# A change to a kernel

A Trainium2 kernel in Tile for eight cores. Each change is traced through the code before it is run; then its result is given, and at the end why.

## The inputs

From the reference program:

~~~python
kernel_name = 'mk_adaln_ffn_d1_seqx_r4_e3c43f'
~~~

The reference program's inputs, by name, type and shape, before any split over the cores:

~~~text
x: bfloat16 [16, 256, 512]
cond_2048: bfloat16 [16, 512]
L0_cond_W_emb: bfloat16 [512, 1024]
L0_cond_b_emb: bfloat16 [1024]
L0_cond_g_norm: bfloat16 [512]
L0_cond_W_qkv: bfloat16 [512, 1536]
L0_cond_g_q: bfloat16 [32]
L0_cond_g_k: bfloat16 [32]
L0_cond_W_out: bfloat16 [512, 512]
L0_ffn_w_fc: bfloat16 [2048, 512]
L0_ffn_w_proj: bfloat16 [512, 2048]
~~~

## The kernel

This version passes the check below.

~~~python
import ml_dtypes
import numpy as np
from concourse import mybir
import concourse.bass as bass
from concourse.libnrt import ArmIdentity
from concourse.kernels.custom_comms.operand import get_peer_info
BF = mybir.dt.bfloat16
F32 = mybir.dt.float32
ALU = mybir.AluOpType
ACT = mybir.ActivationFunctionType
AX = mybir.AxisListType
ALL8 = ("core_a", "core_b", "hbm")
GROUPS = [list(range(8))]
EPS = 1e-6
LOGIT_SAFE = 64.0
CLIP = (128.0 - 1e-6) / 128.0
def input_shard_spec():
    return {
        "x": (ALL8, None, None),
        "cond_2048": (ALL8, None),
        "L0_ffn_w_fc": (ALL8, None),
        "L0_ffn_w_proj": (None, ALL8),
    }
def kernel(tc, ins, outs):
    nc = tc.nc
    x_d, cond_d = ins["x"], ins["cond_2048"]
    wemb_d, bemb_d, gn_d = ins["L0_cond_W_emb"], ins["L0_cond_b_emb"], ins["L0_cond_g_norm"]
    wqkv_d, gq_d, gk_d, wout_d = ins["L0_cond_W_qkv"], ins["L0_cond_g_q"], ins["L0_cond_g_k"], ins["L0_cond_W_out"]
    wfc_d, wproj_d = ins["L0_ffn_w_fc"], ins["L0_ffn_w_proj"]
    out_d = outs[0]
    const_np = np.zeros((128, 288), np.float32)
    const_np[:, 0:128] = np.eye(128)
    for p in range(128):
        const_np[p, 128 + p // 32] = 1.0 / 32
        for u in range(4):
            const_np[32 * u + p // 32, 160 + p] = 1.0
    const_d = nc.inline_tensor(const_np.astype(ml_dtypes.bfloat16), name="consts")
    def follow(later, earlier):
        tc.add_manual_dep(later.ins, earlier.ins.name, mybir.DependencyInfo(mybir.DependencyClass.NoSync, mybir.DependencyReason.DATA), reason="issue order")
    with tc.sbuf_pool(name="sb", bufs=1) as sb, tc.sbuf_pool(name="wk", bufs=2) as wk, tc.sbuf_pool(name="w1", bufs=1) as w1, tc.psum_pool(name="ps", bufs=2) as ps:
        with tc.manual_schedule(engines={mybir.EngineType.PE}):
            nc.scalar.preload_act_table_set("natural_log_exp_and_others")
            small = sb.tile([20, 128], BF, name="small")
            gsm = sb.tile([2, 128], BF, name="gsm")
            consts = sb.tile([128, 288], BF, name="consts_sb")
            xt = sb.tile([128, 4, 512], BF, name="xt")
            wemb = sb.tile([128, 4, 1024], BF, name="wemb", tag="early")
            wqkv = sb.tile([128, 4, 1536], BF, name="wqkv")
            wfp = sb.tile([128, 2, 1024], BF, name="wfp")
            wout = sb.tile([128, 4, 512], BF, name="wout")
            wemb_v = wemb_d[:, :].rearrange("(c p) n -> p c n", p=128)
            wqkv_v = wqkv_d[:, :].rearrange("(c p) n -> p c n", p=128)
            x_v = x_d[:, :, :].rearrange("b (t p) d -> p b t d", p=128)
            nc.scalar.dma_start(out=small[0:8, :], in_=cond_d[:, :].rearrange("b (c p) -> (b c) p", p=128))
            nc.scalar.dma_start(out=small[8:16, :], in_=bemb_d[:].rearrange("(c p) -> c p", p=128))
            nc.scalar.dma_start(out=small[16:20, :], in_=gn_d[:].rearrange("(c p) -> c p", p=128))
            nc.sync.dma_start(out=xt[:, 0:2, :], in_=x_v[:, 0])
            nc.sync.dma_start(out=consts[:, 0:128], in_=const_d[:, 0:128])
            nc.sync.dma_start(out=xt[:, 2:4, :], in_=x_v[:, 1])
            nc.sync.dma_start(out=wemb[:, 0:2, :], in_=wemb_v[:, 0:2, :])
            nc.sync.dma_start(out=wemb[:, 2:4, :], in_=wemb_v[:, 2:4, :])
            nc.sync.dma_start(out=gsm[0:1, :].rearrange("o (r d) -> o r d", r=4), in_=gq_d[:].unsqueeze(0).unsqueeze(0).broadcast_to((1, 4, 32)))
            nc.sync.dma_start(out=gsm[1:2, :].rearrange("o (r d) -> o r d", r=4), in_=gk_d[:].unsqueeze(0).unsqueeze(0).broadcast_to((1, 4, 32)))
            nc.sync.dma_start(out=wqkv[:, :, 0:256], in_=wqkv_v[:, :, 0:256])
            nc.sync.dma_start(out=wqkv[:, :, 512:768], in_=wqkv_v[:, :, 512:768])
            nc.sync.dma_start(out=consts[:, 128:288], in_=const_d[:, 128:288])
            nc.sync.dma_start(out=wfp[:, 0, :].rearrange("p (a b) -> p a b", a=2), in_=wfc_d[:, :].rearrange("(a p) d -> p a d", p=128))
            nc.sync.dma_start(out=wfp[:, 1, :].rearrange("p (a b) -> p a b", a=4), in_=wproj_d[:, :].rearrange("(a p) d -> p a d", p=128))
            for col, n in ((1024, 512), (256, 256), (768, 256)):
                nc.sync.dma_start(out=wqkv[:, :, col:col + n], in_=wqkv_v[:, :, col:col + n])
            nc.sync.dma_start(out=wout[:], in_=wout_d[:, :].rearrange("(c p) n -> p c n", p=128))
            ident = consts[:, 0:128]
            blk = consts[:, 128:160]
            sel = consts[:, 160:288]
            ones = sb.tile([128, 512], BF, name="ones")
            nc.vector.memset(ones[:], 1.0)
            onesf = sb.tile([128, 128], F32, name="onesf")
            nc.vector.memset(onesf[:], 1.0)
            epst = sb.tile([128, 1], F32, name="epst")
            nc.vector.memset(epst[:], EPS)
            halfn = sb.tile([128, 4], F32, name="halfn")
            nc.gpsimd.memset(halfn[:], -0.5)
            p_warm = ps.tile([128, 1024], F32, name="p_warm", tag="big")
            def warm(n, src):
                for _ in range(n):
                    nc.tensor.matmul(p_warm[:, 0:256], ones[:, 0:128], src[:, 0:256], start=True, stop=True)
            ssq = sb.tile([128, 4], F32, name="ssq")
            rx = sb.tile([128, 4], F32, name="rx")
            xs = sb.tile([128, 4, 512], BF, name="xs")
            for b in range(2):
                for t in (2 * b, 2 * b + 1):
                    junk = w1.tile([128, 512], BF, name="junk", tag="junk")
                    nc.scalar.activation(junk[:], xt[:, t, :], ACT.Square, accum_out=ssq[:, t:t + 1])
                bs = slice(2 * b, 2 * b + 2)
                nc.scalar.activation(rx[:, bs], ssq[:, bs], ACT.Ln, bias=epst[:], scale=1.0 / 512)
                nc.scalar.activation(rx[:, bs], rx[:, bs], ACT.Exp, scale=-0.5)
                for t in (2 * b, 2 * b + 1):
                    nc.vector.tensor_scalar(xs[:, t, :], xt[:, t, :], rx[:, t:t + 1], None, ALU.mult)
            warm(24, ones)
            p_small = ps.tile([128, 20], BF, name="p_small", tag="sm")
            nc.tensor.transpose(p_small[:], small[0:20, :], ident[0:20, 0:20])
            smT = sb.tile([128, 20], F32, name="smT")
            nc.vector.tensor_copy(smT[:], p_small[:])
            condT = sb.tile([128, 8], BF, name="condT")
            nc.vector.tensor_copy(condT[:], p_small[:, 0:8])
            xm = sb.tile([128, 4, 512], BF, name="xm")
            p_xs = []
            for b in range(2):
                p_x = ps.tile([128, 4, 256], BF, name="p_x", tag="mid")
                for c in range(4):
                    for t in range(2):
                        nc.tensor.transpose(p_x[:, c, t * 128:(t + 1) * 128], xs[:, 2 * b + t, c * 128:(c + 1) * 128], ident)
                p_xs.append(p_x)
            p_ss = ps.tile([128, 8, 2], F32, name="p_ss", tag="sm")
            for j in range(8):
                for c in range(4):
                    nc.tensor.matmul(p_ss[:, j, :], wemb[:, c, j * 128:(j + 1) * 128], condT[:].rearrange("p (b c) -> p c b", b=2)[:, c, :], start=(c == 0), stop=(c == 3))
            ss = sb.tile([128, 8, 2], F32, name="ss")
            nc.vector.tensor_tensor(ss[:], p_ss[:], smT[:, 8:16].unsqueeze(2).broadcast_to((128, 8, 2)), ALU.add)
            aa = sb.tile([128, 4, 2], F32, name="aa")
            nc.vector.scalar_tensor_tensor(aa[:], ss[:, 0:4, :], 1.0, smT[:, 16:20].unsqueeze(2).broadcast_to((128, 4, 2)), ALU.add, ALU.mult)
            warm(14, xs[:, 3, :])
            for b in range(2):
                bt = slice(b * 256, (b + 1) * 256)
                for c in range(4):
                    if c % 2 == 0 or (b, c) == (1, 3):
                        last_v = nc.vector.tensor_scalar(xm[:, c, bt], p_xs[b][:, c, :], aa[:, c, b:b + 1], ss[:, 4 + c, b:b + 1], ALU.mult, ALU.add)
                    else:
                        last_a = nc.scalar.activation(xm[:, c, bt], p_xs[b][:, c, :], ACT.Identity, scale=aa[:, c, b:b + 1], bias=ss[:, 4 + c, b:b + 1])
            p_g = ps.tile([128, 2], BF, name="p_g", tag="sm")
            nc.tensor.transpose(p_g[:], gsm[:], ident[0:2, 0:2])
            gT = sb.tile([128, 2], F32, name="gT")
            nc.vector.tensor_copy(gT[:], p_g[:])
            gqk = sb.tile([128, 1], F32, name="gqk")
            nc.vector.tensor_tensor(gqk[:], gT[:, 0:1], gT[:, 1:2], ALU.mult)
            gqkb = sb.tile([128, 1], BF, name="gqkb")
            nc.vector.tensor_copy(gqkb[:], gqk[:])
            p_gr = ps.tile([1, 128], F32, name="p_gr", tag="sm")
            nc.tensor.matmul(p_gr[:], gqkb[:], ident, start=True, stop=True)
            gmax = sb.tile([1, 1], F32, name="gmax")
            nc.vector.tensor_reduce(gmax[:], p_gr[:], AX.X, ALU.max, apply_absolute_value=True)
            flag = sb.tile([1, 1], mybir.dt.int32, name="flag")
            nc.vector.tensor_scalar(flag[:], gmax[:], LOGIT_SAFE / 32.0 ** 0.5, None, ALU.is_gt)
            asum = sb.tile([128, 2], F32, name="asum")
            allsum = sb.tile([1, 8, 2], F32, name="allsum")
            gam = sb.tile([128, 2], F32, name="gam")
            thr = sb.tile([128, 2], F32, name="thr")
            nthr = sb.tile([128, 2], F32, name="nthr")
            wT = sb.tile([128, 2, 1024], BF, name="wT")
            wall = sb.tile([128, 8, 2048], BF, name="wall")
            def w_sum():
                junkw = w1.tile([128, 1024], BF, name="junkw", tag="junk")
                follow(nc.vector.tensor_reduce(asum[:, 0:1], wfp[:, 0, :], AX.X, ALU.add, apply_absolute_value=True), last_v)
                follow(nc.scalar.activation(junkw[:], wfp[:, 1, :], ACT.Abs, accum_out=asum[:, 1:2]), last_a)
                p_as = ps.tile([128, 2], F32, name="p_as", tag="sm")
                nc.tensor.matmul(p_as[:], onesf[:], asum[:], start=True, stop=True)
                mysum = sb.tile([1, 2], F32, name="mysum")
                nc.vector.tensor_copy(mysum[:], p_as[0:1, :])
                with tc.collective(replica_groups=GROUPS, shared_outs=[allsum[:]], sems=1) as cc:
                    (recv,) = cc.sems
                    inc = cc.remote_dma_broadcast_einops(allsum[:], mysum[:], remote_sem=recv, repeat="R p f -> S p R f")
                    cc.wait_inc(recv, inc, acquire=[allsum[:]])
            def w_thr():
                p_gm = ps.tile([128, 8, 2], F32, name="p_gm", tag="sm")
                nc.tensor.matmul(p_gm[:].rearrange("p a b -> p (a b)"), onesf[0:1, :], allsum[:].rearrange("p a b -> p (a b)"), start=True, stop=True)
                gsum = sb.tile([128, 2], F32, name="gsum")
                nc.vector.tensor_reduce(gsum[:], p_gm[:].rearrange("p a b -> p b a"), AX.X, ALU.add)
                nc.vector.tensor_scalar(gam[:], gsum[:], 1.0 / (2048 * 512), None, ALU.mult)
                nc.vector.tensor_scalar(thr[:], gam[:], EPS, 0.5, ALU.add, ALU.mult)
                nc.vector.tensor_scalar(nthr[:], thr[:], -1.0, None, ALU.mult)
            def w_ternary(i):
                eng = nc.vector
                neg = wk.tile([128, 1024], BF, name="neg", tag="hc")
                eng.tensor_scalar(neg[:], wfp[:, i, :], nthr[:, i:i + 1], None, ALU.is_lt)
                pos = wk.tile([128, 1024], BF, name="pos", tag="hh")
                eng.tensor_scalar(pos[:], wfp[:, i, :], thr[:, i:i + 1], None, ALU.is_gt)
                return pos, neg
            def w_sub(pn):
                wtn = wk.tile([128, 1024], BF, name="wtn", tag="hT")
                nc.vector.tensor_tensor(wtn[:], pn[0][:], pn[1][:], ALU.subtract)
                return wtn
            def w_trans(i, wtn):
                p_w = ps.tile([128, 1024], BF, name="p_w", tag="mid")
                if i == 0:
                    for c in range(4):
                        for a in range(2):
                            nc.tensor.transpose(p_w[:, c * 256 + a * 128:c * 256 + (a + 1) * 128], wtn[:, a * 512 + c * 128:a * 512 + (c + 1) * 128], ident)
                    nc.vector.tensor_copy(wT[:, i, :], p_w[:])
                else:
                    for c in range(2):
                        for a in range(4):
                            nc.tensor.transpose(p_w[:, c * 512 + a * 128:c * 512 + (a + 1) * 128], wtn[:, a * 256 + c * 128:a * 256 + (c + 1) * 128], ident)
                    nc.vector.tensor_copy(wT[:, i, :], p_w[:])
            def w_send():
                with tc.collective(replica_groups=GROUPS, shared_outs=[wall[:]], sems=1) as cc:
                    (recv,) = cc.sems
                    inc = cc.remote_dma_broadcast_einops(wall[:], wT[:].rearrange("p a b -> p (a b)"), remote_sem=recv, repeat="R p f -> S p R f")
                    cc.wait_inc(recv, inc, acquire=[wall[:]])
            qT = sb.tile([128, 4, 512], BF, name="qT")
            kT = sb.tile([128, 4, 512], BF, name="kT")
            vt = sb.tile([128, 4, 512], BF, name="vt")
            oT = sb.tile([128, 4, 512], BF, name="oT")
            def emit_v(t, act=False):
                p_v = ps.tile([128, 512], F32, name="p_v", tag="mid")
                for c in range(4):
                    nc.tensor.matmul(p_v[:], xm[:, c, t * 128:(t + 1) * 128], wqkv[:, c, 1024:1536], start=(c == 0), stop=(c == 3))
                if act:
                    nc.scalar.copy(vt[:, t, :], p_v[:])
                else:
                    nc.vector.tensor_copy(vt[:, t, :], p_v[:])
            raws, rss = {}, {}
            pqs = {}
            def qk_a(g, parts=(0, 1)):
                if 0 in parts:
                    raws[g] = sb.tile([128, 2, 512], BF, name=f"raw{g}"), wk.tile([128, 2, 512], BF, name="sq")
                    pqs[g] = ps.tile([128, 2, 512], F32, name="p_q", tag="big")
                for i in parts:
                    col = i * 512 + g * 128
                    for c in range(4):
                        nc.tensor.matmul(pqs[g][:, i, :], wqkv[:, c, col:col + 128], xm[:, c, :], start=(c == 0), stop=(c == 3))
            def qk_r(g):
                rw, sq = raws[g]
                if g != 3:
                    nc.scalar.copy(rw[:], pqs[g][:])
                else:
                    nc.vector.tensor_copy(rw[:], pqs[g][:])
                nc.vector.tensor_tensor(sq[:], rw[:], rw[:], ALU.mult)
            def qk_m(gs):
                n = 64 * len(gs)
                p_ms = ps.tile([128, 512], F32, name="p_ms", tag="sm")
                for u in range(2 * len(gs)):
                    nc.tensor.matmul(p_ms[32 * u:32 * u + 32, :], blk, raws[gs[u // 2]][1][:, u % 2, :], start=True, stop=True, tile_position=(0, 32 * u))
                lnm = wk.tile([128, 512], F32, name="lnm", tag="h")
                nc.scalar.activation(lnm[0:n, :], p_ms[0:n, :], ACT.Ln, bias=epst[0:n, :])
                rs = wk.tile([128, 512], BF, name="rs")
                nc.scalar.activation(rs[0:n, :], lnm[0:n, :], ACT.Exp, scale=-0.5)
                for k, g in enumerate(gs):
                    rss[g] = rs, 2 * k
            def qk_b(g):
                rs, u0 = rss[g]
                pbs = [ps.tile([128, 512], F32, name="p_b", tag="mid") for i in range(2)]
                for i in range(2):
                    r = slice(32 * (u0 + i), 32 * (u0 + i) + 32)
                    nc.tensor.matmul(pbs[i][:], sel[r, :], rs[r, :], start=True, stop=True, tile_position=(32 * (u0 + i), 0))
                nc.vector.tensor_tensor(qT[:, g, :], raws[g][0][:, 0, :], pbs[0][:], ALU.mult)
                nc.vector.scalar_tensor_tensor(kT[:, g, :], raws[g][0][:, 1, :], gqk[:], pbs[1][:], ALU.mult, ALU.mult)
            live = {}
            def L(b, g, hps=(0, 1)):
                for hp in hps:
                    p_l = ps.tile([128, 2, 2, 256], F32, name="p_l", tag="big")
                    for kt in range(2):
                        k0 = b * 256 + kt * 128
                        for j2 in range(2):
                            j = hp * 2 + j2
                            r = slice(32 * j, 32 * j + 32)
                            nc.tensor.matmul(p_l[:, j2, kt, :], kT[r, g, k0:k0 + 128], qT[r, g, b * 256:(b + 1) * 256], start=True, stop=True, tile_position=(32 * j, 0))
                    pt = wk.tile([128, 2, 2, 256], BF, name=f"pt{hp}")
                    exp_ops.append(nc.scalar.activation(pt[:], p_l[:], ACT.Exp, scale=32.0 ** -0.5))
                    live.setdefault((b, g), []).append(pt)
            exp_ops = []
            def P(b, g, fill=0):
                pts = live.pop((b, g))
                p_o = ps.tile([128, 2, 256], F32, name="p_o", tag="sm")
                for _ in range(fill):
                    nc.tensor.matmul(p_o[:].rearrange("p a b -> p (a b)"), ident, ones[:], start=True, stop=True)
                for z in range(2):
                    for kt in range(2):
                        for j in range(4):
                            r = slice(32 * j, 32 * j + 32)
                            h = 4 * g + j
                            w = vt[:, 2 * b + kt, h * 32:(h + 1) * 32] if z == 0 else ones[:, 0:32]
                            nc.tensor.matmul(p_o[r, z, :], w, pts[j // 2][:, j % 2, kt, :], start=(kt == 0), stop=(kt == 1), tile_position=(0, 32 * j))
                rec = wk.tile([128, 256], F32, name="rec")
                if (b, g) in ((0, 2),):
                    nc.vector.reciprocal(rec[:], p_o[:, 1, :])
                else:
                    lns = wk.tile([128, 256], F32, name="lns")
                    nc.scalar.activation(lns[:], p_o[:, 1, :], ACT.Ln)
                    exp_ops.append(nc.scalar.activation(rec[:], lns[:], ACT.Exp, scale=-1.0))
                nc.vector.tensor_tensor(oT[:, g, b * 256:(b + 1) * 256], rec[:], p_o[:, 0, :], ALU.mult)
            qTf, kTf, oTf, vtf = (a[:].rearrange("p c n -> p (c n)") for a in (qT, kT, oT, vt))
            def attend_with_max():
                with tc.For_i(0, 2) as b, tc.For_i(0, 4) as g:
                    base = g * 512 + b * 256
                    qkh = w1.tile([32, 4, 2, 256], BF, name="qkh", tag="junk")
                    for j in range(4):
                        r = slice(32 * j, 32 * j + 32)
                        nc.scalar.copy(qkh[:, j, 0, :], qTf[r, bass.ds(base, 256)])
                        nc.vector.tensor_copy(qkh[:, j, 1, :], kTf[r, bass.ds(base, 256)])
                    vh = w1.tile([128, 2, 128], BF, name="vh", tag="junkm")
                    for kt in range(2):
                        nc.vector.tensor_copy(vh[:, kt, :], vtf[:, bass.ds(b * 1024 + g * 128 + kt * 512, 128)])
                    for qt in range(2):
                        p_ls = [ps.tile([128, 2, 256], F32, name="p_lm", tag="mid") for u in range(2)]
                        for j in range(4):
                            nc.tensor.matmul(p_ls[j // 2][:, j % 2, :], qkh[:, j, 0, qt * 128:(qt + 1) * 128], qkh[:, j, 1, :], start=True, stop=True)
                        mx = wk.tile([128, 3, 4], F32, name="mx")
                        for u in range(2):
                            nc.vector.tensor_reduce(mx[:, 0, 2 * u:2 * u + 2], p_ls[u][:], AX.X, ALU.max)
                        nc.vector.tensor_scalar(mx[:, 0, :], mx[:, 0, :], -(32.0 ** -0.5), None, ALU.mult)
                        pe = wk.tile([128, 4, 256], BF, name="pe", tag="pt0")
                        for j in range(4):
                            nc.scalar.activation(pe[:, j, :], p_ls[j // 2][:, j % 2, :], ACT.Exp, scale=32.0 ** -0.5, bias=mx[:, 0, j:j + 1], accum_out=mx[:, 1, j:j + 1])
                        nc.vector.reciprocal(mx[:, 2, :], mx[:, 1, :])
                        p_t = ps.tile([128, 8, 128], BF, name="p_tm", tag="mid")
                        for u in range(8):
                            nc.tensor.transpose(p_t[:, u, :], pe[:, u // 2, (u % 2) * 128:(u % 2 + 1) * 128], ident)
                        peT = wk.tile([128, 8, 128], BF, name="peT", tag="pt1")
                        nc.scalar.copy(peT[:], p_t[:])
                        p_o = ps.tile([128, 4, 32], F32, name="p_om", tag="sm")
                        for u in range(8):
                            nc.tensor.matmul(p_o[:, u // 2, :], peT[:, u, :], vh[:, u % 2, (u // 2) * 32:(u // 2 + 1) * 32], start=(u % 2 == 0), stop=(u % 2 == 1))
                        om = wk.tile([128, 4, 32], BF, name="om")
                        nc.vector.tensor_tensor(om[:], p_o[:], mx[:, 2, :].unsqueeze(2).broadcast_to((128, 4, 32)), ALU.mult)
                        p_ot = ps.tile([128, 128], BF, name="p_ot", tag="mid")
                        nc.tensor.transpose(p_ot[:], om[:].rearrange("p a b -> p (a b)"), ident)
                        nc.vector.tensor_copy(oTf[:, bass.ds(base + qt * 128, 128)], p_ot[:])
            xhT = sb.tile([128, 4, 512], BF, name="xhT")
            mv1 = sb.tile([128, 4, 2], F32, name="mv1")
            r1 = sb.tile([128, 4], F32, name="r1")
            s1 = sb.tile([128, 4], F32, name="s1")
            xhs = {}
            def rstd(out, var, scale, gamma):
                nc.gpsimd.tensor_scalar(out, var, scale, EPS, ALU.mult, ALU.add)
                nc.gpsimd.tensor_tensor(out, out, halfn[:, 0:1], ALU.pow)
                nc.gpsimd.tensor_tensor(out, out, gamma, ALU.mult)
            def absmax(ga):
                nc.vector.tensor_scalar(ga[:, 0:1], ga[:, 2:3], CLIP, ga[:, 3:4], ALU.mult, ALU.max)
                nc.vector.tensor_scalar(ga[:, 1:2], ga[:, 0:1], -1.0, None, ALU.mult)
            def emit_y(t):
                p_y = ps.tile([128, 512], F32, name="p_y", tag="mid")
                for c in range(4):
                    nc.tensor.matmul(p_y[:], oT[:, c, t * 128:(t + 1) * 128], wout[:, c, :], start=(c == 0), stop=False)
                for c in range(4):
                    nc.tensor.matmul(p_y[:, c * 128:(c + 1) * 128], oT[:, c, t * 128:(t + 1) * 128], ident, start=False, stop=(c == 3))
                st = wk.tile([128, 6], F32, name="st")
                nc.vector.bn_stats(st[:], p_y[:])
                nc.vector.bn_aggr(mv1[:, t, :], st[:])
                rstd(s1[:, t:t + 1], mv1[:, t, 1:2], 1.0, gam[:, 0:1])
                xc = wk.tile([128, 512], BF, name="xc")
                ga = wk.tile([128, 4], F32, name="ga")
                nc.vector.tensor_scalar(xc[:], p_y[:], mv1[:, t, 0:1], -1e30, ALU.subtract, ALU.max, accum_out=ga[:, 2:3])
                junkm = w1.tile([128, 512], BF, name="junkm", tag="junkm")
                nc.vector.tensor_scalar(junkm[:], xc[:], -CLIP, -1e30, ALU.mult, ALU.max, accum_out=ga[:, 3:4])
                absmax(ga)
                xh = wk.tile([128, 512], BF, name="xh")
                nc.vector.tensor_scalar(xh[:], xc[:], ga[:, 0:1], ga[:, 1:2], ALU.min, ALU.max)
                xhs[t] = xh
            def y_trans(t):
                p_t = ps.tile([128, 4, 128], BF, name="p_t", tag="mid")
                for c in range(4):
                    nc.tensor.transpose(p_t[:, c, :], xhs[t][:, c * 128:(c + 1) * 128], ident)
                nc.scalar.copy(xhT[:, :, t * 128:(t + 1) * 128], p_t[:])
            wfcv = wall[:, :, 0:1024].rearrange("p r (c o) -> p r c o", c=4)
            wprv = wall[:, :, 1024:2048].rearrange("p r (c o) -> p r c o", c=2)
            pieces = [(0, 0, 512), (1, 0, 512), (2, 0, 512), (3, 0, 256), (3, 256, 512)]
            gat = [sb.tile([128, 8, c1 - c0], BF, name=f"gat{k}", tag=("gat0", "gat1", "gat2", "early", "gat4")[k]) for k, (_, c0, c1) in enumerate(pieces)]
            res = sb.tile([128, 4, 512], BF, name="res")
            out_v = out_d[:, :, :].rearrange("(r b) (t p) d -> p b t r d", b=2, p=128)
            hst, hhs, hTs, pfs = {}, {}, {}, {}
            def fc(t, half):
                if half == 0:
                    hst[t] = wk.tile([128, 2, 1024], BF, name="h"), wk.tile([128, 2], F32, name="hs")
                h, hs = hst[t]
                p_h = ps.tile([128, 2, 512], F32, name="p_h", tag="big")
                for q in range(2):
                    r = (half * 2 + q) * 2
                    for c in range(4):
                        nc.tensor.matmul(p_h[:, q, :].rearrange("p (a b) -> p a b", a=2), xhT[:, c, t * 128:(t + 1) * 128], wfcv[:, r:r + 2, c, :], start=(c == 0), stop=(c == 3))
                gl = nc.scalar.activation(h[:, half, :], p_h[:].rearrange("p a b -> p (a b)"), ACT.Gelu, scale=s1[:, t:t + 1], accum_out=hs[:, half:half + 1])
                for e in exp_ops[-2:]:
                    follow(gl, e)
                if half == 0:
                    return
                m2 = wk.tile([128, 1], F32, name="m2")
                nc.vector.tensor_scalar(m2[:], hs[:, 0:1], hs[:, 1:2], 1.0 / 2048, ALU.add, ALU.mult)
                hc = wk.tile([128, 2048], BF, name="hc")
                ga = wk.tile([128, 4], F32, name="ga2")
                nc.vector.tensor_scalar(hc[:], h[:].rearrange("p a b -> p (a b)"), m2[:], -1e30, ALU.subtract, ALU.max, accum_out=ga[:, 2:3])
                junkm = w1.tile([128, 2048], BF, name="junkm2", tag="junkm")
                nc.vector.tensor_scalar(junkm[:], hc[:], -CLIP, -1e30, ALU.mult, ALU.max, accum_out=ga[:, 3:4])
                absmax(ga)
                hh = wk.tile([128, 2048], BF, name="hh")
                nc.vector.tensor_scalar(hh[:], hc[:], ga[:, 0:1], ga[:, 1:2], ALU.min, ALU.max)
                hhs[t] = hh, hc
            s2 = sb.tile([128, 4], F32, name="s2")
            def var(t):
                vs = wk.tile([128, 1], F32, name="vs")
                junk2 = w1.tile([128, 2048], BF, name="junk2", tag="junk")
                nc.scalar.activation(junk2[:], hhs[t][1][:], ACT.Square, accum_out=vs[:])
                rstd(s2[:, t:t + 1], vs[:], 1.0 / 2048, gam[:, 1:2])
            def T(t):
                hh = hhs[t][0]
                hTs[t] = hT = wk.tile([128, 16, 128], BF, name="hT")
                for q in range(2):
                    p_t = ps.tile([128, 8, 128], BF, name="p_t2", tag="mid")
                    for c in range(8):
                        nc.tensor.transpose(p_t[:, c, :], hh[:, (q * 8 + c) * 128:(q * 8 + c + 1) * 128], ident)
                    nc.scalar.copy(hT[:, q * 8:(q + 1) * 8, :], p_t[:])
            def proj(t, half):
                if half == 0:
                    pfs[t] = ps.tile([128, 512], F32, name="p_f", tag="sm")
                for c in range(8 * half, 8 * half + 8):
                    nc.tensor.matmul(pfs[t][:], hTs[t][:, c, :], wprv[:, c // 2, c % 2, :], start=(c == 0), stop=(c == 15))
                if half == 1:
                    finish(t, t, 0, 512)
            def proj_cols(t, k, c0, c1):
                pf = ps.tile([128, 512], F32, name="p_f", tag="sm")
                for c in range(16):
                    nc.tensor.matmul(pf[:, 0:c1 - c0], hTs[t][:, c, :], wprv[:, c // 2, c % 2, c0:c1], start=(c == 0), stop=(c == 15))
                pfs[t] = pf
                finish(t, k, c0, c1)
            def finish(t, k, c0, c1):
                nc.vector.scalar_tensor_tensor(res[:, t, c0:c1], pfs[t][:, 0:c1 - c0], s2[:, t:t + 1], xt[:, t, c0:c1], ALU.mult, ALU.add)
                cc = box[0]
                recv = cc.sems[k]
                for arm in tc.SwitchCoreId([mybir.EngineType.Pool, mybir.EngineType.SP], n=128):
                    rank = arm.logical % 8
                    base = arm.logical - rank
                    if rank == 0:
                        total = 0
                        for r in range(1, 8):
                            pr = get_peer_info(_pa_of(base + r), arm.pa)
                            total += bin(pr.peer_dma_mask).count("1")
                        cc.wait_entry_barrier(synchronizes=[gat[k][:]])
                        nc.sync.dma_start(out=out_v[:, t // 2, t % 2, 0, c0:c1], in_=res[:, t, c0:c1])
                        cc.wait_inc(recv, total, acquire=[gat[k][:, 1:8, :]])
                        nc.sync.dma_start(out=out_v[:, t // 2, t % 2, 1:8, c0:c1], in_=gat[k][:, 1:8, :])
                    else:
                        peer = get_peer_info(arm.pa, _pa_of(base))
                        cc.remote_dma(gat[k][:, rank, :], res[:, t, c0:c1], remote_sem=recv, pid=peer.peer_pid, routing_id=peer.peer_routing_id, dma_engine_mask=peer.peer_dma_mask)
            box = []
            qk_a(0)
            qk_r(0)
            w_sum()
            qk_a(1)
            qk_r(1)
            qk_m([0])
            qk_a(2)
            qk_b(0)
            qk_m([1])
            with tc.manual_schedule(engines={mybir.EngineType.Activation, mybir.EngineType.DVE}):
                qk_r(2)
                qk_a(3, (0,))
                L(0, 0, (0,))
                w_thr()
                qk_m([2])
                pn = w_ternary(0)
                qk_a(3, (1,))
                qk_r(3)
                wt0 = w_sub(pn)
                L(0, 0, (1,))
                emit_v(0, True)
                L(1, 0, (0,))
                emit_v(1)
                L(1, 0, (1,))
                qk_b(1)
                wt1 = w_sub(w_ternary(1))
                P(0, 0)
                qk_m([3])
                emit_v(2, True)
                L(0, 1, (0,))
                w_trans(0, wt0)
                emit_v(3, True)
                L(0, 1, (1,))
                w_trans(1, wt1)
                w_send()
                qk_b(2)
                P(1, 0)
                L(0, 2, (0,))
                qk_b(3)
                L(0, 2, (1,))
                P(0, 1, 1)
                L(0, 3)
                P(0, 2, 2)
                L(1, 1)
                P(0, 3, 2)
                unsafe = nc.values_load(flag[0:1, 0:1], min_val=0, max_val=1)
                L(1, 2)
                emit_y(0)
                P(1, 1, 2)
                L(1, 3)
                emit_y(1)
                P(1, 2, 2)
                P(1, 3, 2)
                y_trans(0)
                y_trans(1)
                with tc.If(unsafe == 1):
                    attend_with_max()
                    emit_y(0)
                    y_trans(0)
                    emit_y(1)
                    y_trans(1)
                nc.scalar.preload_act_table_set("gelu_and_others")
                fc(0, 0)
                emit_y(2)
                emit_y(3)
                fc(0, 1)
                fc(1, 0)
                y_trans(2)
                fc(1, 1)
                y_trans(3)
                with tc.collective(replica_groups=GROUPS, shared_outs=[g[:] for g in gat], sems=5) as cc:
                    box.append(cc)
                    fc(2, 0)
                    T(0)
                    var(0)
                    fc(2, 1)
                    T(1)
                    proj(0, 0)
                    proj(0, 1)
                    var(1)
                    fc(3, 0)
                    fc(3, 1)
                    T(2)
                    proj(1, 0)
                    proj(1, 1)
                    proj(2, 0)
                    var(2)
                    T(3)
                    proj(2, 1)
                    var(3)
                    proj_cols(3, 3, 0, 256)
                    proj_cols(3, 4, 256, 512)
_PA = {}
def _pa_of(logical):
    if not _PA:
        for k in range(128):
            a = ArmIdentity(k, n=128)
            _PA[a.logical] = a.pa
    return _PA[logical]
~~~

## The check

Each version is built for the chip and then run in the instruction-level simulator with its race detector on. The run must end, and the outputs must be finite and agree with the reference within bounds. A version can fail by a data race, a semaphore race, a deadlock, NaN or inf, wrong values, a read of memory that it has not written, or a refusal by the build. The simulator fills memory that was never written with NaN and refuses most reads of bytes that still belong to an earlier tile. Tile gives a tile its slot at its first write; tiles of one tag take their slots in the order in which the code first writes them, while other ready work may be reordered; a deadlock over slots is found when the kernel is built.

## Change 1, to the kernel above

~~~diff
--- before.py
+++ after.py
@@ -51,13 +51,13 @@
             wemb_v = wemb_d[:, :].rearrange("(c p) n -> p c n", p=128)
             wqkv_v = wqkv_d[:, :].rearrange("(c p) n -> p c n", p=128)
             x_v = x_d[:, :, :].rearrange("b (t p) d -> p b t d", p=128)
-            nc.scalar.dma_start(out=small[0:8, :], in_=cond_d[:, :].rearrange("b (c p) -> (b c) p", p=128))
-            nc.scalar.dma_start(out=small[8:16, :], in_=bemb_d[:].rearrange("(c p) -> c p", p=128))
-            nc.scalar.dma_start(out=small[16:20, :], in_=gn_d[:].rearrange("(c p) -> c p", p=128))
             nc.sync.dma_start(out=xt[:, 0:2, :], in_=x_v[:, 0])
-            nc.sync.dma_start(out=consts[:, 0:128], in_=const_d[:, 0:128])
             nc.sync.dma_start(out=xt[:, 2:4, :], in_=x_v[:, 1])
             nc.sync.dma_start(out=wemb[:, 0:2, :], in_=wemb_v[:, 0:2, :])
+            nc.sync.dma_start(out=consts[:, 0:128], in_=const_d[:, 0:128])
+            nc.sync.dma_start(out=small[0:8, :], in_=cond_d[:, :].rearrange("b (c p) -> (b c) p", p=128))
+            nc.sync.dma_start(out=small[8:16, :], in_=bemb_d[:].rearrange("(c p) -> c p", p=128))
+            nc.sync.dma_start(out=small[16:20, :], in_=gn_d[:].rearrange("(c p) -> c p", p=128))
             nc.sync.dma_start(out=wemb[:, 2:4, :], in_=wemb_v[:, 2:4, :])
             nc.sync.dma_start(out=gsm[0:1, :].rearrange("o (r d) -> o r d", r=4), in_=gq_d[:].unsqueeze(0).unsqueeze(0).broadcast_to((1, 4, 32)))
             nc.sync.dma_start(out=gsm[1:2, :].rearrange("o (r d) -> o r d", r=4), in_=gk_d[:].unsqueeze(0).unsqueeze(0).broadcast_to((1, 4, 32)))
@@ -133,14 +133,6 @@
             nc.vector.tensor_copy(gT[:], p_g[:])
             gqk = sb.tile([128, 1], F32, name="gqk")
             nc.vector.tensor_tensor(gqk[:], gT[:, 0:1], gT[:, 1:2], ALU.mult)
-            gqkb = sb.tile([128, 1], BF, name="gqkb")
-            nc.vector.tensor_copy(gqkb[:], gqk[:])
-            p_gr = ps.tile([1, 128], F32, name="p_gr", tag="sm")
-            nc.tensor.matmul(p_gr[:], gqkb[:], ident, start=True, stop=True)
-            gmax = sb.tile([1, 1], F32, name="gmax")
-            nc.vector.tensor_reduce(gmax[:], p_gr[:], AX.X, ALU.max, apply_absolute_value=True)
-            flag = sb.tile([1, 1], mybir.dt.int32, name="flag")
-            nc.vector.tensor_scalar(flag[:], gmax[:], LOGIT_SAFE / 32.0 ** 0.5, None, ALU.is_gt)
             asum = sb.tile([128, 2], F32, name="asum")
             allsum = sb.tile([1, 8, 2], F32, name="allsum")
             gam = sb.tile([128, 2], F32, name="gam")
@@ -244,6 +236,16 @@
                     nc.tensor.matmul(pbs[i][:], sel[r, :], rs[r, :], start=True, stop=True, tile_position=(32 * (u0 + i), 0))
                 nc.vector.tensor_tensor(qT[:, g, :], raws[g][0][:, 0, :], pbs[0][:], ALU.mult)
                 nc.vector.scalar_tensor_tensor(kT[:, g, :], raws[g][0][:, 1, :], gqk[:], pbs[1][:], ALU.mult, ALU.mult)
+            def logit_flag():
+                gqkb = sb.tile([128, 1], BF, name="gqkb")
+                nc.vector.tensor_copy(gqkb[:], gqk[:])
+                p_gr = ps.tile([1, 128], F32, name="p_gr", tag="sm")
+                nc.tensor.matmul(p_gr[:], gqkb[:], ident, start=True, stop=True)
+                gmax = sb.tile([1, 1], F32, name="gmax")
+                nc.vector.tensor_reduce(gmax[:], p_gr[:], AX.X, ALU.max, apply_absolute_value=True)
+                flag = sb.tile([1, 1], mybir.dt.int32, name="flag")
+                nc.vector.tensor_scalar(flag[:], gmax[:], LOGIT_SAFE / 32.0 ** 0.5, None, ALU.is_gt)
+                return flag
             live = {}
             def L(b, g, hps=(0, 1)):
                 for hp in hps:
@@ -353,8 +355,8 @@
                 nc.scalar.copy(xhT[:, :, t * 128:(t + 1) * 128], p_t[:])
             wfcv = wall[:, :, 0:1024].rearrange("p r (c o) -> p r c o", c=4)
             wprv = wall[:, :, 1024:2048].rearrange("p r (c o) -> p r c o", c=2)
-            pieces = [(0, 0, 512), (1, 0, 512), (2, 0, 512), (3, 0, 256), (3, 256, 512)]
-            gat = [sb.tile([128, 8, c1 - c0], BF, name=f"gat{k}", tag=("gat0", "gat1", "gat2", "early", "gat4")[k]) for k, (_, c0, c1) in enumerate(pieces)]
+            pieces = [(0, 0, 512), (1, 0, 512), (2, 0, 256), (2, 256, 512), (3, 0, 256), (3, 256, 512)]
+            gat = [sb.tile([128, 8, c1 - c0], BF, name=f"gat{k}", tag=("gat0", "gat1", "gat2", "gat3", "early", "gat5")[k]) for k, (_, c0, c1) in enumerate(pieces)]
             res = sb.tile([128, 4, 512], BF, name="res")
             out_v = out_d[:, :, :].rearrange("(r b) (t p) d -> p b t r d", b=2, p=128)
             hst, hhs, hTs, pfs = {}, {}, {}, {}
@@ -403,32 +405,40 @@
                 for c in range(8 * half, 8 * half + 8):
                     nc.tensor.matmul(pfs[t][:], hTs[t][:, c, :], wprv[:, c // 2, c % 2, :], start=(c == 0), stop=(c == 15))
                 if half == 1:
-                    finish(t, t, 0, 512)
-            def proj_cols(t, k, c0, c1):
+                    fold(t, 0, 512)
+                    ship([t])
+            def proj_cols(t, c0, c1):
                 pf = ps.tile([128, 512], F32, name="p_f", tag="sm")
                 for c in range(16):
                     nc.tensor.matmul(pf[:, 0:c1 - c0], hTs[t][:, c, :], wprv[:, c // 2, c % 2, c0:c1], start=(c == 0), stop=(c == 15))
                 pfs[t] = pf
-                finish(t, k, c0, c1)
-            def finish(t, k, c0, c1):
+                fold(t, c0, c1)
+            def fold(t, c0, c1):
                 nc.vector.scalar_tensor_tensor(res[:, t, c0:c1], pfs[t][:, 0:c1 - c0], s2[:, t:t + 1], xt[:, t, c0:c1], ALU.mult, ALU.add)
+            def ship(ks):
                 cc = box[0]
-                recv = cc.sems[k]
                 for arm in tc.SwitchCoreId([mybir.EngineType.Pool, mybir.EngineType.SP], n=128):
                     rank = arm.logical % 8
                     base = arm.logical - rank
-                    if rank == 0:
-                        total = 0
-                        for r in range(1, 8):
-                            pr = get_peer_info(_pa_of(base + r), arm.pa)
-                            total += bin(pr.peer_dma_mask).count("1")
-                        cc.wait_entry_barrier(synchronizes=[gat[k][:]])
-                        nc.sync.dma_start(out=out_v[:, t // 2, t % 2, 0, c0:c1], in_=res[:, t, c0:c1])
-                        cc.wait_inc(recv, total, acquire=[gat[k][:, 1:8, :]])
-                        nc.sync.dma_start(out=out_v[:, t // 2, t % 2, 1:8, c0:c1], in_=gat[k][:, 1:8, :])
-                    else:
-                        peer = get_peer_info(arm.pa, _pa_of(base))
-                        cc.remote_dma(gat[k][:, rank, :], res[:, t, c0:c1], remote_sem=recv, pid=peer.peer_pid, routing_id=peer.peer_routing_id, dma_engine_mask=peer.peer_dma_mask)
+                    peer = get_peer_info(arm.pa, _pa_of(base))
+                    for k in ks:
+                        t, c0, c1 = pieces[k]
+                        if rank == 0:
+                            total = 0
+                            for r in range(1, 8):
+                                pr = get_peer_info(_pa_of(base + r), arm.pa)
+                                total += bin(pr.peer_dma_mask).count("1")
+                            cc.wait_entry_barrier(synchronizes=[gat[k][:]])
+                            nc.sync.dma_start(out=out_v[:, t // 2, t % 2, 0, c0:c1], in_=res[:, t, c0:c1])
+                            cc.wait_inc(cc.sems[k], total, acquire=[gat[k][:, 1:8, :]])
+                            nc.sync.dma_start(out=out_v[:, t // 2, t % 2, 1:8, c0:c1], in_=gat[k][:, 1:8, :])
+                        else:
+                            local = cc.sems[6 + k - ks[0]] if len(ks) > 1 else None
+                            cc.remote_dma(gat[k][:, rank, :], res[:, t, c0:c1], remote_sem=cc.sems[k], local_sem=local, pid=peer.peer_pid, routing_id=peer.peer_routing_id, dma_engine_mask=peer.peer_dma_mask)
+                    if rank and len(ks) > 1:
+                        for k in ks:
+                            t, c0, c1 = pieces[k]
+                            cc.wait_inc(cc.sems[6 + k - ks[0]], bin(peer.peer_dma_mask).count("1"), acquire_for_writing=[res[:, t, c0:c1]], block_collective=True)
             box = []
             qk_a(0)
             qk_r(0)
@@ -471,6 +481,7 @@
                 qk_b(3)
                 L(0, 2, (1,))
                 P(0, 1, 1)
+                flag = logit_flag()
                 L(0, 3)
                 P(0, 2, 2)
                 L(1, 1)
@@ -500,7 +511,7 @@
                 y_trans(2)
                 fc(1, 1)
                 y_trans(3)
-                with tc.collective(replica_groups=GROUPS, shared_outs=[g[:] for g in gat], sems=5) as cc:
+                with tc.collective(replica_groups=GROUPS, shared_outs=[g[:] for g in gat], sems=10) as cc:
                     box.append(cc)
                     fc(2, 0)
                     T(0)
@@ -515,13 +526,14 @@
                     T(2)
                     proj(1, 0)
                     proj(1, 1)
-                    proj(2, 0)
+                    proj_cols(2, 0, 256)
                     var(2)
                     T(3)
-                    proj(2, 1)
+                    proj_cols(2, 256, 512)
                     var(3)
-                    proj_cols(3, 3, 0, 256)
-                    proj_cols(3, 4, 256, 512)
+                    proj_cols(3, 0, 256)
+                    proj_cols(3, 256, 512)
+                    ship([2, 3, 4, 5])
 _PA = {}
 def _pa_of(logical):
     if not _PA:
~~~

### Trace

1. The diff in order.
 - Loads: the three `small` DMAs move from `nc.scalar` to `nc.sync`; `consts[:, 0:128]` moves behind `wemb[:, 0:2, :]`.
 - The block `gqkb`, `p_gr` (tag "sm"), `gmax`, `flag` leaves the prologue, becomes `logit_flag()`, and is called after `P(0, 1, 1)`.
 - `pieces` grows from 5 to 6; `gat` gets six tiles with tags gat0, gat1, gat2, gat3, early, gat5.
 - `finish` is split into `fold` (DVE write of `res`) and `ship` (core switch, remote DMA, waits). `ship` takes a list; with several pieces it uses `cc.sems[6..9]` as local semaphores.
 - `proj_cols` loses `k` and calls only `fold`.
 - `sems=5` becomes `sems=10`.
 - Schedule: `proj(2, 0)` and `proj(2, 1)` become `proj_cols(2, 0, 256)` and `proj_cols(2, 256, 512)`; one `ship([2, 3, 4, 5])` stands at the end.

2. Loads. Does any reader of `small` or `consts` come before its write? The first reader is `nc.tensor.transpose(p_small[:], small[0:20, :], ident[0:20, 0:20])`, after all the DMAs in the code. The three transfers cover partitions 0-7, 8-15 and 16-19, all of 0-19. `warm(24, ones)` reads only `ones`. These are plain copies, which the Trainium skill (DMA: Bandwidth & Descriptors) allows from SP. One queue does not order completions, but the transpose waits on each writer through Tile. Only timing changes.

3. `logit_flag()`. Its operands: `gqk` is written in the prologue, before `qk_b(0)`. The PE, ACT and DVE orders are now fixed by hand, so a cycle is possible in principle. DVE order: `P(0, 1)` multiply, `gqkb` copy, reduce of `p_gr`, `flag`. PE order: the matmuls of `P(0, 1)`, the `p_gr` matmul, then `L(0, 3)`. The `p_gr` matmul waits for the `gqkb` copy, which sits behind the `P(0, 1)` multiply. That multiply needs the ACT Ln and Exp, which sit behind the exps of `L(0, 2)`, whose PE work is already issued. No edge leads forward.

4. Slots of "sm" (2 bufs): `p_o(1,0)`, `p_o(0,1)`, `p_gr`, `p_o(0,2)`. `p_gr` takes the slot of `p_o(1,0)`, released by a DVE multiply earlier in the order. `p_o(0,2)` takes that of `p_o(0,1)`, released by the multiply before the `gqkb` copy. In the prologue, without `p_gr`, `p_as` follows `p_g` and takes the slot of `p_ss`, released by the add into `ss`; `p_ms` then takes that of `p_g`, released by the `gT` copy. Both close.

5. Is `flag` bound before `values_load(flag[0:1, 0:1], ...)`? `flag = logit_flag()` stands before `L(0, 3)`, and the load stands after `P(0, 3, 2)`. Closed.

6. `gat` space per partition. Before: gat0, gat1, gat2 at 8192 B each, early 8192 B (set by `wemb`: 4 x 1024 x 2), gat4 at 8 x 256 x 2 = 4096 B; total 36864 B. After: 8192 + 8192 + 4096 + 4096 + 8192 + 4096 = 36864 B. No growth. The tile on "early" is now `gat[4]`; `wemb` was last read by the `p_ss` matmuls, long before the collective.

7. Piece indices. `proj(0, 1)` calls `ship([0])`, piece (0, 0, 512); `proj(1, 1)` calls `ship([1])`, piece (1, 0, 512). The last ship uses k = 2: (2, 0, 256), k = 3: (2, 256, 512), k = 4: (3, 0, 256), k = 5: (3, 256, 512). Every width matches its `gat[k]`. Rows t = 0..3 and columns 0..511 are all sent.

8. Semaphores. `cc.sems[k]` uses 0..5; the local ones are 6 + k - 2 = 6, 7, 8, 9. Ten are declared, with no overlap. On rank 0 the wait on sem k expects the popcount summed over seven peers, as before, each sem being used by one piece. On other ranks each local wait expects one popcount on its own semaphore. The counting of `local_sem` lies in the builder and is not printed. Do the ranks wait on each other? Rank 0 waits for the remote writes of k = 2, then 3, 4, 5. The senders issue all four before their local waits, so nothing circular appears.

9. `peer = get_peer_info(arm.pa, _pa_of(base))` is now evaluated for rank 0 too, with both addresses equal. The result is unused there, since the final block is guarded by `if rank and len(ks) > 1`. Whether the helper accepts a core as its own peer is not shown, so nothing rests on it.

10. Slots of the tail. `T(3)` writes the third `hT` after `T(1)`, needing the slot of `hTs[1]`, last read in `proj(1, 1)`, which is earlier. The `p_f` tiles on "sm" are freed by `fold`: (2, 0), (2, 256), (3, 0), (3, 256) rotate over two slots, and each `fold` is a DVE instruction right after its matmuls. PSUM use: `pf[:, 0:256]` is 1024 B of one bank with `start` at c = 0 and `stop` at c = 15; legal.

11. Operands of `fold`: `nc.vector.scalar_tensor_tensor(res[:, t, c0:c1], pfs[t][...], s2[:, t:t + 1], xt[...], ALU.mult, ALU.add)`. Who writes `s2[:, t:t+1]` before each call? Only `var(t)` does, through `rstd(s2[:, t:t + 1], ...)`.
 - t = 0: `var(0)` stands before `proj(0, 1)`. Good.
 - t = 1: `var(1)` stands before `proj(1, 1)`. Good.
 - t = 3: `var(3)` stands before both `proj_cols(3, ...)`. Good.
 - t = 2: the order is `proj(1, 1)`, `proj_cols(2, 0, 256)`, `var(2)`, `T(3)`, `proj_cols(2, 256, 512)`. The first call runs `fold(2, 0, 256)` at once and reads `s2[:, 2:3]`, while `var(2)` comes on the next line.

12. Was this so before? `proj(2, 0)` only accumulated c = 0..7; `finish` ran in `proj(2, 1)`, after `var(2)`. The split moved the read of `s2[:, 2:3]` in front of its write.

13. Could the scheduler put `var(2)` first? Dependencies follow the traced order: the read has no earlier writer of column 2, and the later write by GpSimd becomes a write after read. DVE is scheduled by hand besides. So `rstd` waits for the `fold`. The result does not depend on timing.

14. What does column 2 hold? `s2` is an `sb` tile with its own tag and no memset; only columns 0 and 1 are written by then. Its bytes belong to no earlier tile, so they hold the simulator's NaN fill. The product with `pfs[2]` is NaN, and `res[:, 2, 0:256]` becomes NaN on every core. That block goes out both by rank 0's `out_v[..., 0, c0:c1]` DMA and by the remote DMAs.

15. Weighing. Loads, flag, slots, space and semaphore numbers close. The unseen `local_sem` count and self-peer call are only possible faults. The read of `s2[:, 2:3]` one line ahead of `var(2)` is certain on every schedule and comes before the last ship. The tile is partly written and its missing column is filled with NaN, so the expected sign is NaN in `res` and the output; a flag on the unwritten read itself is the nearest alternative.

Verdict before the run: it produces NaN or inf (chance of passing: 3 in 100).

### Result

The version read memory that it had not written, or went out of bounds.

~~~text
concourse.bass_interp.WorkerFailure: Worker process crashed during simulation: 7 (exit code 1)
Worker 7 raised RuntimeError: Attempt to read data for sbuf tensor s2_300 (id: 53) accessed memory that's uninitialized
~~~

## Trying a fix

Step 11 found this fault: worker 7's uninitialized read of s2_300 is column 2 of `s2`, read by the fold inside `proj_cols(2, 0, 256)` one line before `var(2)` writes it. The repair calls `var(2)` first; columns 0, 1 and 3 are already written before their folds.

~~~diff
--- before.py
+++ after.py
@@ -527,6 +527,6 @@
                     proj(1, 0)
                     proj(1, 1)
+                    var(2)
                     proj_cols(2, 0, 256)
-                    var(2)
                     T(3)
                     proj_cols(2, 256, 512)
~~~

`var(2)` needs only `hc` of tile 2 from `fc(2, 1)` and `gam`, so it can stand before both folds and forms no cycle in the ACT and DVE orders. No tile, slot or space total changes. The remaining risk is a fault that the stopped run hid in the final `ship`: the local semaphores 6 to 9, their popcount totals and the blocking waits. Their numbers close in the code, so a pass is likely. Chance of passing: 86 in 100.

The patched version passed the check.

The run confirms the cure in the simulator (the patched version was not run on a chip): `fold` now waits for the real value. It gives up no part of the change, and the ACT, DVE and PE orders stay as they were. Any place from `fc(2, 1)` to the first `proj_cols` would serve. "needs only `hc` of tile 2 from `fc(2, 1)` and `gam`" is false: `rstd` also reads `halfn`, written in the prologue.

## Why change 1 failed

The rule is that Tile makes a read wait only for writers that stand before it in the code; a later writer becomes a write after a read. The check adds that a version can fail by a read of memory that it has not written. Before the change `proj(2, 0)` only accumulated, and the read came in `proj(2, 1)`. On a chip (not run) the projection in `pfs[2]` would be scaled by whatever SBUF held before `xt` is added, so `res[:, 2, 0:256]` would likely be wrong.

The trace in hindsight. The trace found the fault, but not its sign: NaN was expected, and the simulator stopped at the read. Steps 11 to 13 decided it.

Step 14 is false in "The product with `pfs[2]` is NaN, and `res[:, 2, 0:256]` becomes NaN on every core": the read of `s2` was refused, so no product formed. Step 15 is false in "the expected sign is NaN in `res` and the output"; the nearest alternative it named is what came.

Step 10 is false in "`T(3)` writes the third `hT`": it writes the fourth, after `T(0)`, `T(1)` and `T(2)`. The slot named there is right.

Steps 8 and 9 left the `local_sem` count and the self-peer call open. The patched version keeps both and passes, which settles them for the simulator.

To carry over. When a function that accumulated first and finished later is split into pieces that each finish at once, check for each piece that every operand its finishing instruction reads is written before that instruction in the code, over the whole range that it reads. A missing writer gets no wait from dependency tracking, and this simulator refuses most such reads, as it did here.
